# A change to a kernel

A Trainium2 kernel in raw Bass. Each change is traced through the code before it is run; then its result is given, and at the end why.

## The inputs

From the reference program:

~~~python
kernel_name = 'mk_early_fusion_d1_tok_img1024_r4_62aada'
~~~

The reference program's inputs, by name, type and shape:

~~~text
x: float32 [64, 3, 224, 224]
txt: float32 [64, 77, 256]
L0_tok_ln1_w: float32 [768]
L0_tok_W: float32 [256, 768]
L0_tok_ln2_w: float32 [256]
L0_attn_Wqkv: float32 [256, 768]
L0_attn_bqkv: float32 [768]
L0_attn_Wo: float32 [256, 256]
L0_attn_bo: float32 [256]
L0_attn_gamma: float32 [256]
L0_attn_beta: float32 [256]
L0_ffn_Wr: float32 [256, 8]
L0_ffn_W1: float32 [8, 256, 1024]
L0_ffn_W2: float32 [8, 1024, 256]
~~~

## The kernel

This version passes the check below. Parts that the changes do not touch are left out, as marked.

~~~python
import numpy as np
import concourse.bass as bass
import concourse.mybir as mybir
from contextlib import ExitStack
F32 = mybir.dt.float32
BF16 = mybir.dt.bfloat16
U32 = mybir.dt.uint32
ALU = mybir.AluOpType
ACT = mybir.ActivationFunctionType
AX = mybir.AxisListType
P = 128
D = 256
H, DH = 16, 16
HP = 32
NTXT = 77
HW = 14
NIMG = HW * HW
S = NIMG + NTXT
PD = 768
KP = PD // P
NE, FF = 8, 1024
GB = 4
NT = 2 * GB + 1
REM = S - 2 * P
IMG1 = NIMG - P
SB_ = 2 * P + 32
GC = GB * SB_
NQ = H // 4
PARTS = 3
KR = 6 * DH
# ... lines 31 to 38 left out
def at(g, per, k):
    return g * per + (max(k, 0) + 1)
def settle(eng, sem):
    eng.sem_inc(sem, 1)
# ... lines 43 to 53 left out
def build_program(nc, nb, chunk, cuts, patches_tok, patches_T, txt, ln1_w, WT, ln2_w, Wqkv, bqkv, Wo, bo,
                  gamma, beta, Wr, W1, W2, pe, rope, masks, tokens, out):
    ng = nb // GB
# ... lines 57 to 63 left out
    def sem(name):
        s = outer.enter_context(nc.semaphore(name))
        sems.append(s)
        return s
    phase_a(nc, sem, ng, cap, nslot, patches_tok, patches_T, txt, ln1_w, WT, ln2_w, Wqkv, bqkv, Wo, bo,
# ... lines 69 to 71 left out
def phase_a(nc, sem, ng, cap, nslot, patches_tok, patches_T, txt, ln1_w, WT, ln2_w, Wqkv, bqkv, Wo, bo,
# ... lines 73 to 94 left out
    before = sb("before", [P, P], BF16)
# ... lines 96 to 98 left out
    pT = union[:, 0:2 * KP * NIMG].rearrange("p (r k n) -> p r k n", r=2, k=KP)
    ptok = union[:, 2 * KP * NIMG:2 * KP * NIMG + 2 * PD].rearrange("p (r n) -> p r n", r=2)
# ... lines 101 to 107 left out
    ve1 = sb("ve1", [P, 2 * GB])
    rs1 = sb("rs1", [P, 2 * GB])
# ... lines 110 to 113 left out
    hN = sb("hN", [P, NT, D])
# ... lines 115 to 131 left out
    Vbd = sb("Vbd", [P, GB, NQ, P])
# ... lines 133 to 137 left out
    O_sb = sb("O_sb", [P, NQ, 2 * GB * P + GB * 32])
# ... lines 139 to 184 left out
    pool_set = sem("pool_set")
    rows_set = sem("rows_set")
    settled = sem("settled")
# ... lines 188 to 190 left out
    def csem(name, dma=False):
        s = sem(name)
        credit.append((s, dma))
        return s
    ptok_in = [csem(f"ptok_in{i}", 1) for i in range(2)]
    pT_in = [csem(f"pT_in{i}", 1) for i in range(2)]
    txt_in = csem("txt_in", 1)
    ptok_used = csem("ptok_used")
    rs1_in, rs1_ready = csem("rs1_in"), csem("rs1_ready")
    rs2_in, rs2_ready = csem("rs2_in"), csem("rs2_ready")
    z_ready, z_used = csem("z_ready"), csem("z_used")
# ... lines 202 to 204 left out
    hN_taken = csem("hN_taken")
    xn_ready, xT_tr, xT_in = csem("xn_ready"), csem("xT_tr"), csem("xT_in")
    qkv_ready, qkv_used = csem("qkv_ready"), csem("qkv_used")
    rope_done = csem("rope_done")
    hi_ready, parts_ready = csem("hi_ready"), csem("parts_ready")
    vbd_ready = csem("vbd_ready")
    fill_ready = csem("fill_ready")
    fill_dve, fill_act = csem("fill_dve"), csem("fill_act")
    cs_ready = csem("cs_ready")
    ct_ready = csem("ct_ready")
    cv_done, ca_done = csem("cv_done"), csem("ca_done")
    s_ready, p_ready = csem("s_ready"), csem("p_ready")
    r_ready, pr_ready = csem("r_ready"), csem("pr_ready")
    pv_done, av_ready, o_used = csem("pv_done"), csem("av_ready"), csem("o_used")
# ... lines 219 to 227 left out
    oh_ready, rk_ready, slot_ready = csem("oh_ready"), csem("rk_ready"), csem("slot_ready")
    outw = csem("outw", 1)
    scat = sem("scat")
    scattered = csem("scattered")
    filled = csem("filled", 1)
# ... lines 233 to 264 stand in the diff
            return s4[:, :, slots, :]
        return s4[:, :, slots[0]:slots[1] + 1:2, :]
    def max_rows(qd, i):
        src = b01[KR:KR + PARTS, i % 2 * 512:(i % 2 + 1) * 512].bitcast(BF16)
        dst = qh[KR:KR + PARTS, qd % 2, :, :].rearrange("p j (b n) -> p j b n", b=GB)
# ... lines 270 to 275 stand in the diff
        if t < 2 * GB:
            c0 = (t // 2) * SB_ + (t % 2) * P
            return ap[:, :, c0:c0 + P]
        return ap.rearrange("p f (b n) -> p f b n", b=GB)[:, :, :, 2 * P:SB_]
    @block.sync
    def _(sp):
        for s, dma in credit:
            sp.sem_inc(s, 16 if dma else 1)
        sp.dma_start(g1[:, :], ln1_w).then_inc(const_in, 16)
        sp.dma_start(A_sb[:, :, :], WT.rearrange("(k p) n -> p k n", p=P)).then_inc(const_in, 16)
        sp.dma_start(wqkv[:, :, :], Wqkv.rearrange("(k p) n -> p k n", p=P)).then_inc(const_in, 16)
        sp.dma_start(wo[:, :, :], Wo.rearrange("(k p) n -> p k n", p=P)).then_inc(const_in, 16)
        sp.dma_start(wr[:, :, :], Wr.rearrange("(k p) n -> p k n", p=P)).then_inc(const_in, 16)
        for dst, src in ((g2, ln2_w), (bq, bqkv), (bos, bo), (gam, gamma), (bet, beta)):
            sp.dma_start(dst[:, :], src.partition_broadcast(P)).then_inc(const_in, 16)
        sp.dma_start(pes[:, :, :], pe).then_inc(const_in, 16)
        sp.dma_start(rop[:, :, :, :], rope).then_inc(const_in, 16)
        sp.dma_start(msk[:, :], masks).then_inc(const_in, 16)
        sp.dma_start(tokr[:, :], tokens).then_inc(const_in, 16)
        sp.wait_ge(pool_set, 1)
        per = nslot // (NFILL * 4)
        assert per * NFILL * 4 == nslot and per <= P
# ... lines 298 to 304 stand in the diff
                sp.dma_start(out[bass.ds(g * GB + b, 1), 0:2 * P, :].rearrange("a (c p) d -> p (a c) d", p=P),
# ... lines 306 to 337 stand in the diff
            act.wait_ge(xT_tr, at(g, 9, t - 1))
            act.activation(xn[:, t % 2, :], hN[:, t, :], ACT.Identity, bias=nmN[:, t:t + 1],
                           scale=rsN[:, t:t + 1]).then_inc(xn_ready, 1)
        def x_tile_a(g, t):
            act.wait_ge(qkv_ready, at(g, 9, t - 1))
            act.wait_ge(xT_tr, at(g, 9, t + 1))
# ... lines 344 to 350 stand in the diff
                last = act.activation(part(t, x, high), src.unsqueeze(2).broadcast_to([P, 2, 2, P]), ACT.Copy)
            last.then_inc(hi_ready, 1)
        def t_tile_a(g, t):
            act.wait_ge(wo_ready, at(g, 9, t))
            act.wait_ge(aT_ready, at(g, 9, t + 1))
# ... lines 356 to 364 left out
                if 1 <= s < NT + 1:
                    x_tile_a(g, s - 1)
                if 3 <= s < NT + 3:
                    x_tile_b(g, s - 3)
        def c_rows(g, qd, i):
# ... lines 370 to 380 stand in the diff
                for b in range(GB):
                    last = act.activation(dst[:, :, b], src[:, :, b], ACT.Copy)
                last.then_inc(fill_act, 1)
        def o_out(g, qd, b):
            act.wait_ge(av_ready, at(g, 16, qd * GB + b + 1))
            act.activation(O_sb[:, qd, b * 2 * P:(b + 1) * 2 * P], b7[:, 0:2 * P], ACT.Copy)
            act.activation(O_sb[:, qd, 2 * GB * P + 32 * b:2 * GB * P + 32 * b + REM], b7[:, 2 * P:S], ACT.Copy
                           ).then_inc(o_used, 1)
        def attn(g, nxt, emb):
            if nxt:
                act.wait_ge(z_ready, at(g + 1, 8, 8))
                act.wait_ge(ptok_used, at(g + 1, 8, 8))
            act.wait_ge(qkv_used, at(g, 9, 9))
            for b in range(GB):
                for j in range(4):
                    last = act.activation(Vbd[32 * j:32 * j + 32, b, :, 32 * j:32 * j + DH + 1],
# ... lines 397 to 404 stand in the diff
                for b in range(GB):
                    for j in range(4):
                        n = (qd * GB + b) * 4 + j
                        act.wait_ge(s_ready, at(g, 64, n + 1))
                        act.wait_ge(pv_done, at(g, 16, (n - PRING) // 4 + 1 if n >= PRING else 0))
# ... lines 410 to 418 stand in the diff
                    act.wait_ge(r_ready, at(g, 16, m + 1))
                    act.wait_ge(av_ready, at(g, 16, m - 1 if m >= 2 else 0))
                    act.activation(probr[:, m % 2, :], b6[:, 0:S], ACT.Exp,
                                   scale=float(DH) ** -0.5).then_inc(pr_ready, 1)
                if qd + 1 < NQ:
                    c_rows(g, qd + 1, 2)
# ... lines 425 to 434 stand in the diff
                if nxt and 1 <= s < NT + 1:
                    x_tile_a(g + 1, s - 1)
                if 1 <= s < NT + 1:
                    t_tile_a(g, s - 1)
                if nxt and 3 <= s < NT + 3:
# ... lines 440 to 459 stand in the diff
        attn(ng - 1, False, False)
    @block.gpsimd
    def _(pool):
        pool.memset(pay[:, 0:4, 0:ROW - 1], 0.0)
        pool.memset(pay[:, 0:4, ROW - 1:ROW], BIG).then_inc(pool_set, 1)
# ... lines 465 to 471 left out
        pool.memset(hN[:, :, :], 0.0)
# ... lines 473 to 475 left out
        pool.memset(base[:, :], 0.0).then_inc(pool_set, 1)
        pool.wait_ge(pool_set, 2)
        for m in (idf, idb):
            pool.affine_select(out=m[:, :], in_=m[:, :], compare_op=ALU.not_equal, fill=1.0, base=0,
                               pattern=[[-1, P]], channel_multiplier=1)
        pool.affine_select(out=before[:, :], in_=before[:, :], compare_op=ALU.is_gt, fill=0.0, base=0,
                           pattern=[[1, P]], channel_multiplier=-1)
        for b in range(GB):
            last = pool.affine_select(out=fromb[:, b, :], in_=fromb[:, b, :], compare_op=ALU.is_ge, fill=0.0,
                                      base=-32 * b, pattern=[[1, P]], channel_multiplier=0)
        last.then_inc(pool_set, 1)
        pool.wait_ge(const_in, 16 * NCONST)
        pool.wait_ge(pool_set, 3)
        pool.tensor_scalar(V[:, 2 * GB, :, DH], V[:, 2 * GB, :, DH], msk[:, 0:1], 1.0, ALU.mult, ALU.mult
                           ).then_inc(pool_set, 1)
        ex = Chain(pool, p_stepE, 8)
        xx = Chain(pool, p_stepX, 3 * NT)
        tt = Chain(pool, p_stepT, 2 * NT)
# ... lines 494 to 504 stand in the diff
            if 2 <= p < GB + 2:
                for i in (2 * (p - 2), 2 * (p - 2) + 1):
                    r = tile_rows(i)
                    pool.wait_ge(zn_ready, at(g, 8, i + 1))
                    if i == 0:
                        pool.wait_ge(hN_taken, at(g, 1, 0))
                    ex.link(pool.tensor_tensor(zz[0:r, i % 4, :], zz[0:r, i % 4, :], g2[0:r, :], ALU.mult))
                    pool.tensor_tensor(hN[0:r, i, :], zz[0:r, i % 4, :], pes[0:r, i % 2, :], ALU.add
                                       ).then_inc(emb_ready, 1)
            if p == NE_STEPS - 1:
                ex.end()
# ... lines 516 to 521 stand in the diff
            kind = 2 if t == 2 * GB else t % 2
            x4 = qks[:, t % 2, :].rearrange("p (s a m) -> p s a m", s=4, a=2)
            r4 = rot[:, :].rearrange("p (s a m) -> p s a m", s=4, a=2)
            x3 = qks[:, t % 2, :].rearrange("p (s d h) -> p s d h", s=8, d=DH // 2)
            def table(i, n):
# ... lines 527 to 535 left out
        def attn(g, nxt, emb):
            tt.start(g)
            pool.wait_ge(hN_taken, at(g, 1, 1))
            pool.wait_ge(filled, for_dma(0, 0, NFILL))
            pool.wait_ge(scattered, at(g, 1, 0))
            pool.wait_ge(outw, for_dma(g, 8, 0))
            for t in range(NT):
                x, h = pay[:, t, 0:D], hC[:, t, :]
                settle(pool, settled)
                tt.link(pool.tensor_scalar(x, h, mvC[:, t, 0:1], rsC[:, t:t + 1], ALU.subtract, ALU.mult))
                pool.tensor_tensor(h, h, bet[:, :], ALU.add)
                tt.link(pool.tensor_tensor(x, x, bos[:, :], ALU.add))
                pool.sem_inc(xb_ready, 1)
            tt.end()
            if nxt:
                xx.start(g + 1)
            for s in range(NT + 7):
                if nxt and 2 <= s < NT + 2:
                    rope_tile(g + 1, s - 2)
                if 2 <= s < NT + 2:
                    t = s - 2
                    inv_sqrt(rsA[:, t:t + 1], veA[:, t:t + 1], 1, rsA_in, rsA_ready, at(g, 9, t + 1))
# ... lines 558 to 563 stand in the diff
                xx.end()
            if emb:
                for p in range(NT + 7 - TAIL, NE_STEPS):
                    e_step(g + 2, p)
            pool.wait_ge(slot_ready, at(g, 1, 1))
            settle(pool, settled)
            for t in range(NT):
                pool.indirect_dma_start(out=xe, out_offset=bass.IndirectOffsetOnAxis(ap=slotu[:, t:t + 1], axis=0),
                                        in_=pay[:, t, :], in_offset=None, bounds_check=nslot - 1,
                                        oob_is_err=False).then_inc(scat, 16)
            pool.wait_ge(scat, 16 * NT * (g + 1))
            pool.sem_inc(scattered, 1)
# ... lines 576 to 581 left out
        with pool.Fori(0, ng - 2) as g:
            attn(g, True, True)
        attn(ng - 2, True, False)
        attn(ng - 1, False, False)
    @block.vector
    def _(dve):
        ce = Chain(dve, v_stepE, 6 * GB + 2)
        cx = Chain(dve, v_stepX, 2 * NT + 2)
# ... lines 590 to 596 stand in the diff
        dve.memset(kh[KR:P, :, :, :], 0.0).then_inc(rows_set, 1)
        dve.wait_ge(rows_set, 1)
        for r in range(2):
            ones_rows = kh[KR:KR + PARTS, r, :, :].rearrange("p j (b n) -> p j b n", b=GB)
            dve.memset(ones_rows[:, :, :, 0:S], 1.0)
        dve.wait_ge(const_in, 16 * NCONST)
        for k in range(KP):
            last = dve.tensor_scalar(A_sb[:, k, :], A_sb[:, k, :], g1[:, k:k + 1], None, ALU.mult)
        last.then_inc(A_ready, 1)
        dve.wait_ge(cs_ps, 1)
# ... lines 607 to 613 stand in the diff
                for c in range(2):
                    r = tile_rows(c)
                    dve.wait_ge(ptok_in[c], for_dma(g, 4, p + 1))
                    pt = ptok[0:r, c, :].rearrange("p (a n) -> p a n", a=2)
                    dve.bn_stats(st[0:r, c, 0:6], pt[:, 0, :])
                    dve.bn_stats(st[0:r, c, 6:12], pt[:, 1, :]).then_inc(ptok_used, 1)
                dve.wait_ge(ptok_used, at(g, 8, 2 * p + 2))
                settle(dve, settled)
                for c in range(2):
                    r = tile_rows(c)
                    last = dve.bn_aggr(mv1[0:r, 2 * p + c, :], st[0:r, c, :])
                ce.link(last)
# ... lines 626 to 631 stand in the diff
                    r = tile_rows(i)
                    zi = zz[0:r, i % 4, :]
                    dve.wait_ge(emb_ready, at(g, 8, i - 3))
                    dve.wait_ge(z_ready, at(g, 8, i + 1))
                    dve.scalar_tensor_tensor(zi, csum[0:r, :], nm1[0:r, i:i + 1], z_ps[i % 2][0:r, :],
# ... lines 637 to 640 left out
                settle(dve, settled)
                for i in (2 * q, 2 * q + 1):
                    r = tile_rows(i)
                    last = dve.bn_aggr(mv2[0:r, i, :], st2[0:r, i % 2, :])
                ce.link(last)
                dve.wait_ge(rs1_ready, at(g, GB, q + 1))
                for i in (2 * q, 2 * q + 1):
                    last = dve.tensor_scalar(ve2[:, i:i + 1], mv2[:, i, 1:2], rs1[:, i:i + 1], rs1[:, i:i + 1],
# ... lines 649 to 652 left out
            if 2 <= p < GB + 2:
# ... lines 654 to 656 left out
                ce.link(dve.tensor_tensor(rs2[:, pair], rp2[:, pair], rs1[:, pair], ALU.mult))
                for i in (2 * q, 2 * q + 1):
                    r = tile_rows(i)
# ... lines 660 to 662 left out
            if p >= 3:
                q = p - 3
                if q == 0:
                    dve.wait_ge(txt_in, for_dma(g, 8, 8))
                dve.wait_ge(emb_ready, at(g, 8, 2 * q + 2))
                for t in (2 * q, 2 * q + 1) + ((2 * GB,) if p == NE_STEPS - 1 else ()):
                    last = dve.bn_stats(stN[:, t, :], hN[:, t, :])
            if p == NE_STEPS - 1:
                ce.link(last)
                settle(dve, settled)
                for t in range(NT):
                    last = dve.bn_aggr(mvN[:, t, :], stN[:, t, :])
                ce.link(last)
                dve.tensor_scalar(veN[:, :], mvN[:, :, 1], EPS, None, ALU.add).then_inc(rsN_in, 1)
# ... lines 677 to 682 stand in the diff
            dve.scalar_tensor_tensor(nmN[:, :], mvN[:, :, 0], -1.0, rsN[:, :], ALU.mult, ALU.mult
                                     ).then_inc(nmN_ready, 1)
        def x_bias(g, t):
            dve.wait_ge(qkv_ready, at(g, 9, t + 1))
            dve.wait_ge(parts_ready, at(g, 9, t - 1))
# ... lines 688 to 696 left out
            ins.then_inc(qkv_used, 1)
        def x_parts(g, t):
            dve.wait_ge(hi_ready, at(g, 9, t + 1))
            dve.wait_ge(parts_ready, at(g, 9, t))
            sides = []
            for x, high, mid, low in ((0, Q_HIGH[0], Q_MID, Q_LOW), (1, K_HIGH[0], K_MID, K_LOW)):
                cols = slice(x * D, (x + 1) * D)
                sides.append((qks[:, t % 2, cols].rearrange("p (s n) -> p s n", s=2),
# ... lines 705 to 714 left out
            last.then_inc(parts_ready, 1)
# ... lines 716 to 723 left out
        def t_res(g, t):
# ... lines 725 to 731 left out
            settle(dve, settled)
# ... lines 733 to 740 left out
        def t_stats(g, t):
            dve.wait_ge(h2_ready, at(g, 9, t + 1))
            ctn.link(dve.bn_stats(stB[:, :], pay[:, t, 0:D]))
            settle(dve, settled)
# ... lines 745 to 751 left out
        def take(g):
            dve.wait_ge(xn_ready, at(g, 9, 9))
            dve.tensor_copy(hC[:, :, :], hN[:, :, :])
            dve.tensor_copy(mvC[:, :, :], mvN[:, :, :])
            cx.link(dve.tensor_copy(rsC[:, :], rsN[:, :]))
            dve.sem_inc(hN_taken, 1)
# ... lines 758 to 764 left out
                    x_parts(g, s - 3)
            take(g)
            cx.end()
        def attn(g, nxt, emb):
            if nxt:
# ... lines 770 to 784 stand in the diff
                ca.link(dve.scalar_tensor_tensor(csr[:, :, :], mt, -1.0, cs[:, :, :, 0], ALU.mult, ALU.subtract))
                ca.link(dve.tensor_copy(cs[:, :, :, 1], csr[:, :, :]))
                ca.link(dve.tensor_tensor(cs[:, :, :, 2], csr[:, :, :], cs[:, :, :, 1], ALU.subtract))
                dve.sem_inc(cs_ready, 1)
                for i in (0, 1, 3):
                    dve.wait_ge(ct_ready, at(g, 5 * NQ, 5 * qd + i + 1))
                    dst, src = max_rows(qd, i)
                    if i:
                        dve.tensor_copy(dst, src).then_inc(cv_done, 1)
                    else:
                        for j in range(4):
                            last = dve.tensor_copy(dst[:, j], src[:, j])
                        last.then_inc(cv_done, 1)
            ca.end()
            ctn.start(g)
            if nxt:
                cx.start(g + 1)
            for s in range(NT + 7):
                if s < NT:
                    t_norm(g, s)
                if nxt and 2 <= s < NT + 2:
                    if s == 2:
                        dve.wait_ge(av_ready, at(g, 16, 16))
# ... lines 808 to 811 left out
                if nxt and 3 <= s < NT + 3:
# ... lines 813 to 815 left out
                if 4 <= s < NT + 4:
                    t_stats(g, s - 4)
                if 5 <= s < NT + 5:
                    t_y(g, s - 5)
                if nxt and s == TAIL:
# ... lines 821 to 826 stand in the diff
            route_1(g)
            if emb:
                e_step(g + 2, GB)
            route_2(g)
            if emb:
                for p in range(GB + 1, NE_STEPS):
                    e_step(g + 2, p)
        def route_1(g):
            cr.start(g)
            dve.wait_ge(lg_ready, at(g, 9, 9))
            settle(dve, settled)
# ... lines 838 to 840 left out
            settle(dve, settled)
# ... lines 842 to 891 left out
        with dve.Fori(0, ng - 2) as g:
            attn(g, True, True)
        attn(ng - 2, True, False)
        attn(ng - 1, False, False)
    @block.tensor
    def _(pe_):
        mm = pe_.matmul
        pe_.wait_ge(A_ready, 1)
        pe_.wait_ge(pool_set, 4)
# ... lines 901 to 904 left out
        def e_pair(g, b):
            if b == 0:
                pe_.wait_ge(qkv_used, at(g, 9, 0))
            for c in range(2):
                i, r = 2 * b + c, tile_rows(c)
                if c == 0:
                    pe_.wait_ge(pT_in[b % 2], for_dma(g, 2, b // 2 + 1))
                pe_.wait_ge(z_used, at(g, 8, i - 1))
                for k in range(KP):
                    last = mm(z_ps[c][0:r, :], pT[:, b % 2, k, c * P:c * P + r], A_sb[:, k, :],
                              start=(k == 0), stop=(k == KP - 1))
                last.then_inc(z_ready, 1)
# ... lines 917 to 919 left out
        def x_transpose(g, t):
            pe_.wait_ge(xn_ready, at(g, 9, t + 1))
            pe_.wait_ge(xT_in, at(g, 9, t))
# ... lines 923 to 925 left out
        def x_project(g, t):
            pe_.wait_ge(xT_in, at(g, 9, t + 1))
            pe_.wait_ge(qkv_used, at(g, 9, t))
# ... lines 929 to 932 left out
                          start=(k == 0), stop=(k == 1))
            last.then_inc(qkv_ready, 1)
        def run(g):
            for s in range(NT + 3):
                if 1 <= s < NT + 1:
# ... lines 938 to 958 stand in the diff
                    for j in range(4):
                        h = 4 * qd + j
                        rows = par[:, t, 2 * x + h // 8, :, :].rearrange("p s n -> p (s n)")
                        first = (Q_PAIR, K_PAIR)[x] * P
                        to = slice((4 * x + j) * P, (4 * x + j + 1) * P)
# ... lines 964 to 975 stand in the diff
                    for b in range(GB):
# ... lines 977 to 982 stand in the diff
            elif i == 4:
                pe_.wait_ge(ca_done, at(g, 2 * NQ, 2 * qd + 1))
            elif i > 1:
                pe_.wait_ge(cv_done, at(g, 3 * NQ, 3 * qd + i - 1))
            dst = b01[KR:KR + PARTS, i % 2 * 512:(i % 2 + 1) * 512].bitcast(BF16)
            for k in range(4 if i == 0 else 2 * GB):
                last = pe_.transpose(dst[:, k * P:(k + 1) * P], cs[:, 2 * GB, k, :] if i == 0 else cs[:, k, i - 1, :],
                                     idb[:, :])
            last.then_inc(ct_ready, 1)
        def score_unit(g, qd, b, j):
            n = (qd * GB + b) * 4 + j
            pe_.wait_ge(p_ready, at(g, 64, n - 1))
            if b == 0:
                if j % 2 == 0:
                    pe_.wait_ge(cv_done, at(g, 3 * NQ, 3 * qd + 2 + j // 2))
                else:
                    pe_.wait_ge(ca_done, at(g, 2 * NQ, 2 * qd + 1 + j // 2))
# ... lines 1000 to 1011 left out
        def value_unit(g, qd, b, c):
# ... lines 1013 to 1021 left out
                              start=(c == 0), stop=False, skip_group_check=True)
                if c == 1:
                    last.then_inc(pv_done, 1)
            else:
                pe_.wait_ge(pr_ready, at(g, 16, m + 1))
# ... lines 1027 to 1037 stand in the diff
                pe_.wait_ge(s_, at(g, 9, 0))
            pe_.wait_ge(z_used, at(g + 1, 8, 8) if nxt else at(g + 1, 8, 0))
            pe_.wait_ge(slot_ready, at(g, 1, 0))
# ... lines 1041 to 1055 stand in the diff
                        max_turn(g, qd + 1, 0)
                        max_turn(g, qd + 1, 1)
                    score_rem(g, qd, b)
                for c in range(3):
                    value_unit(g, qd, GB - 1, c)
                    if qd + 1 < NQ:
                        max_turn(g, qd + 1, 2 + c)
            pe_.wait_ge(cv_done, at(g, 3 * NQ, 3 * NQ))
            pe_.wait_ge(ca_done, at(g, 2 * NQ, 2 * NQ))
            pe_.wait_ge(p_ready, at(g, 64, 64))
            pe_.wait_ge(pr_ready, at(g, 16, 16))
            for s in range(NT + 7):
                if nxt and 1 <= s < NT + 1:
                    x_transpose(g + 1, s - 1)
                if s < NT:
# ... lines 1071 to 1074 left out
                    for qd in range(NQ):
# ... lines 1076 to 1094 left out
                if nxt and 1 <= s < NT + 1:
# ... lines 1096 to 1103 left out
                if 6 <= s < NT + 6:
                    t = s - 6
                    pe_.wait_ge(yT_in, at(g, 9, t + 1))
                    for k in range(2):
                        last = mm(lg_ps[:, t, :], yTs[:, k * P:(k + 1) * P], wr[:, k, :], start=(k == 0), stop=(k == 1))
# ... lines 1109 to 1114 stand in the diff
            mm(rk_ps, onesb[:, :], ctb[:, :, :].rearrange("p t e -> p (t e)"), start=False, stop=False,
               skip_group_check=True)
            for b in range(GB):
                mm(rk_ps[:, 2 * GB * NE:NT * NE], fromb[:, b, :], pairb[:, b, :], start=False, stop=(b == GB - 1),
                   skip_group_check=True)
# ... lines 1120 to 1125 stand in the diff
        attn(ng - 2, True, False)
        attn(ng - 1, False, False)
    ctx.close()
def phase_b(nc, sem, cap, ntok, chunk, cuts, xe, W1, W2, out_rows):
    ctx = ExitStack()
# ... lines 1131 to 1137 left out
    offs = [sum(cuts[:i]) for i in range(NC)]
# ... lines 1139 to 1153 left out
    def csem(name, dma=False):
        s = sem(name)
        credit.append((s, dma))
# ... lines 1157 to 1161 left out
    id_ready, id_zero, settled = sem("id_ready"), sem("id_zero"), sem("out_settled")
# ... lines 1163 to 1168 left out
    def _(sp):
        for s, dma in credit:
            sp.sem_inc(s, 16 if dma else 1)
        def weights(expert, buf):
            sp.dma_start(w1[:, buf, :, :], W1[bass.ds(expert, 1), :, :].rearrange("a (k p) n -> p (a k) n", p=P)
                         ).then_inc(w_in[buf], 16)
            sp.dma_start(w2[:, buf, :, :], W2[bass.ds(expert, 1), :, :].rearrange("a (k p) n -> p (a k) n", p=P)
                         ).then_inc(w_in[buf], 16)
        def pair(e2, last):
            for c in range(UN):
                sp.wait_ge(ob_ready, at(e2, UN * NC, (c - RB + 1) * NC if c >= RB else 0))
                settle(sp, settled)
                for i in range(NC):
                    sp.dma_start(rows[0:cuts[i], c % RB, i, :],
                                 xe[bass.ds(e2 * (2 * cap) + (c * chunk + offs[i]), cuts[i]), :]).then_inc(rows_in[c % RB], 16)
                if c == 0:
                    weights(e2 * 2 + 1, 1)
                if c == nch and not last:
                    sp.wait_ge(o_ready, at(e2, UN * NC, nch * NC))
                    settle(sp, settled)
                    weights(e2 * 2 + 2, 0)
        weights(0, 0)
        with sp.Fori(0, NE // 2 - 1) as e2:
# ... lines 1192 to 1194 left out
    def _(pool):
        pool.memset(idf[:, :], 0.0).then_inc(id_zero, 1)
        pool.wait_ge(id_zero, 1)
        pool.affine_select(out=idf[:, :], in_=idf[:, :], compare_op=ALU.not_equal, fill=1.0, base=0,
                           pattern=[[-1, P]], channel_multiplier=1).then_inc(id_ready, 1)
        with pool.Fori(0, NE // 2) as e2:
            for c in range(UN):
                pool.wait_ge(ob_ready, at(e2, UN * NC, (c + 1) * NC))
                settle(pool, settled)
                for i in range(NC):
                    pool.indirect_dma_start(
                        out=out_rows, out_offset=bass.IndirectOffsetOnAxis(ap=idx[0:cuts[i], c % RB, i:i + 1], axis=0),
# ... lines 1207 to 1211 left out
    def _(dve):
# ... lines 1213 to 1235 left out
        with dve.Fori(0, NE // 2) as e2:
# ... lines 1237 to 1245 left out
    def _(act):
        def turn(e2, c):
# ... lines 1248 to 1251 left out
        with act.Fori(0, NE // 2) as e2:
            turn(e2, 0)
            for c in range(UN):
                for f in range(0, KF, 2):
# ... lines 1256 to 1259 left out
                    if f == 2 and c + 1 < UN:
                        turn(e2, c + 1)
    @block.tensor
    def _(pe_):
        mm = pe_.matmul
        pe_.wait_ge(id_ready, 1)
        def turn(e2, c):
# ... lines 1267 to 1274 left out
        with pe_.Fori(0, NE // 2) as e2:
            turn(e2, 0)
            for c in range(UN):
# ... lines 1278 to 1281 left out
                for f in range(KF):
# ... lines 1283 to 1288 left out
                    if f == 1 and c + 1 < UN:
                        turn(e2, c + 1)
# ... lines 1291 to 1300 left out
def host_constants():
# ... lines 1302 to 1308 left out
    pe[:IMG1, 1] = pos[P:]
# ... lines 1310 to 1315 left out
    valid = (row % 32 < REM).astype(np.float32)
# ... lines 1317 to 1327 left out
_ORDER = ["patches_tok", "patches_T", "txt", "ln1_w", "WT", "ln2_w", "Wqkv", "bqkv", "Wo", "bo",
          "gamma", "beta", "Wr", "W1", "W2", "pe", "rope", "masks", "tokens"]
def lay_out(i):
# ... lines 1331 to 1337 left out
    a = {
        "patches_tok": p, "patches_T": p.reshape(nb, NIMG, KP, P).transpose(0, 3, 2, 1),
        "txt": i["txt"], "ln1_w": np.asarray(i["L0_tok_ln1_w"]).reshape(KP, P).T, "WT": np.asarray(i["L0_tok_W"]).T,
# ... lines 1341 to 1346 left out
def kernel(**inputs):
# ... lines 1348 to 1350 left out
    nb = arrays["txt"].shape[0]
# ... lines 1352 to 1358 left out
~~~

## The check

Each version is built for the chip and then run in the instruction-level simulator with its race detector on. The run must end, and the outputs must be finite and agree with the reference within bounds. A version can fail by a data race, a semaphore race, a deadlock, NaN or inf, wrong values, a read of memory that it has not written, or a refusal by the build. The simulator fills memory that was never written with NaN and refuses most reads of bytes that still belong to an earlier tile. The race detector takes semaphore waits and drains, with what follows from them, as order. Queue order serves between TensorE's matmuls and transposes, except in the row-tile case below; on another engine it does not order a compute instruction's write after an earlier compute instruction's read, whatever the distance. It also counts as data races, when nothing orders them, two engines on one PSUM bank and 32-partition quadrant, reads included; two matmuls from different row tiles of one tiling mode into one bank and quadrant; and two Pool instructions in which different Q7 cores both read or both write the same 16 partitions, the cores being counted from each operand's start partition. A wait on an engine's compute instruction covers its earlier compute instructions. Most reads of SBUF or PSUM bytes last written under another tensor's name are refused, padding included.

## Change 1, to the kernel above

~~~diff
--- before.py
+++ after.py
@@ -233,32 +233,43 @@
     v_stepE, v_stepX, v_stepA, v_stepT, v_stepR = (csem("v_step" + c) for c in "EXATR")
     p_stepX, p_stepT, p_stepE = csem("p_stepX"), csem("p_stepT"), csem("p_stepE")
     NFILL = 39
+    NWARM, NWARM0 = 1, 4
     NE_STEPS = GB + 3
     TAIL = NT + 3
+    PATCH_STEPS = (5, 8, 11, 13)
     NCONST = 14
     NWARM = 2
-    fills = [("turn", 2 * GB)]
-    for b in range(GB):
-        fills += [("turn", 2 * b), ("turn", 2 * b + 1)]
-        fills += [("max", j, t) for j in range(4) for t in (2 * b, 2 * b + 1)]
-    fills += [("max", j, 2 * GB) for j in range(4)]
+    maxima = [[("max", 0, j, t) for j in range(4) for t in (2 * b, 2 * b + 1)] for b in range(GB)]
+    rem_maxima = [("max", 0, j, 2 * GB) for j in range(4)]
+    early = [("turn", 0, t) for t in (2 * GB, *range(2 * GB))]
+    fills = early + sum(maxima, []) + rem_maxima
+    for qd in range(1, NQ):
+        fills += [("turn", qd, t) for t in (2 * GB, 0, 1)]
+        for b in range(GB):
+            for i, (_, _, j, t) in enumerate(maxima[b]):
+                fills.append(("max", qd, j, t))
+                if b + 1 < GB and i % 3 == 1 and i < 6:
+                    fills.append(("turn", qd, 2 * b + 2 + i // 3))
+        fills += [("max", qd, j, 2 * GB) for _, _, j, _ in rem_maxima]
     NF = len(fills)
-    FILL_UNITS = 13
-    by_act = [f[0] == "turn" and f[1] % 2 == 0 for f in fills]
+    NFQ = NF // NQ
+    by_act = [f[0] == "turn" and (f[1] == 0 or f[2] % 2 == 0) for f in fills]
     NF_ACT = sum(by_act)
     NF_DVE = NF - NF_ACT
+    FILL_UNITS = 13
     block = ctx.enter_context(nc.Block())
     def for_dma(g, per, k):
         return at(g, per, k) * 16
-    def fill_turned(qd, k):
-        t = fills[k][1]
+    def quad_fills(qd, unit=None):
+        ks = range(len(early) if qd == 0 else qd * NFQ, (qd + 1) * NFQ)
+        return [k for k in ks if unit is None or k % NFQ * FILL_UNITS // NFQ == unit]
+    def fill_turned(k):
+        _, qd, t = fills[k]
         src = b01[0:KR, k % 2 * 512:(k % 2 + 1) * 512].bitcast(BF16)
         dst = hat[0:KR, qd % 2].rearrange("p x j n -> p (x j) n")
         if t < 2 * GB:
             return tile_cols(dst, t), src.rearrange("p (f n) -> p f n", f=8)
         return tile_cols(dst, t), src.rearrange("p (f b n) -> p f b n", f=8, b=GB)
-    def fill_unit(k):
-        return k * FILL_UNITS // NF
     def part(t, x, slots):
         s4 = par[:, t, 2 * x:2 * x + 2, :, :]
         if isinstance(slots, int):
@@ -270,6 +281,9 @@
         if i == 0:
             return dst[:, :, :, 2 * P:SB_], src[:, 0:4 * P].rearrange("p (j b n) -> p j b n", j=4, b=GB)
         return dst[:, i - 1, :, 0:2 * P], src.rearrange("p (b n) -> p b n", b=GB)
+    def early_fills(s):
+        n = NT + 7 - TAIL
+        return [k for k in range(len(early)) if k * n // len(early) == s - TAIL]
     def tile_rows(i):
         return P if i % 2 == 0 else IMG1
     def tile_cols(ap, t):
@@ -298,7 +312,48 @@
         for i in range(NFILL):
             sp.dma_start(xe[i * per * 4:(i + 1) * per * 4, :].rearrange("(p r) n -> p r n", r=4),
                          pay[0:per, 0:4, :]).then_inc(filled, 16)
-        def attn(g, nxt, emb):
+        def pT_load(g, b):
+            if b >= 2:
+                sp.wait_ge(z_ready, at(g, 8, 2 * (b - 1)))
+                settle(sp, settled)
+            sp.dma_start(pT[:, b % 2, :, :], patches_T[bass.ds(g * GB + b, 1), :, :, :]
+                         .rearrange("a p k n -> p (a k) n")).then_inc(pT_in[b % 2], 16)
+        def ptok_load(g, b):
+            if b >= 1:
+                sp.wait_ge(ptok_used, at(g, 8, 2 * b))
+                settle(sp, settled)
+            for c in range(2):
+                r = tile_rows(c)
+                sp.dma_start(ptok[0:r, c, :], patches_tok[bass.ds(g * GB + b, 1), c * P:c * P + r, :]
+                             .rearrange("a p n -> p (a n)")).then_inc(ptok_in[c], 16)
+        def text_loads(g):
+            sp.wait_ge(hN_taken, at(g, 1, 0))
+            settle(sp, settled)
+            for b in range(GB):
+                sp.dma_start(hN[IMG1:P, 2 * b + 1, :], txt[bass.ds(g * GB + b, 1), 0:P - IMG1, :]
+                             .rearrange("a p d -> p (a d)")).then_inc(txt_in, 16)
+                sp.dma_start(hN[32 * b:32 * b + REM, 2 * GB, :], txt[bass.ds(g * GB + b, 1), P - IMG1:NTXT, :]
+                             .rearrange("a p d -> p (a d)")).then_inc(txt_in, 16)
+        def loads(g):
+            if g == 1:
+                sp.wait_ge(ptok_used, at(g, 8, 0))
+                sp.wait_ge(z_ready, at(g, 8, 0))
+            ptok_load(g, 0)
+            pT_load(g, 0)
+            pT_load(g, 1)
+            ptok_load(g, 1)
+            text_loads(g)
+            for b in (2, 3):
+                ptok_load(g, b)
+                pT_load(g, b)
+        def attn(g, emb):
+            if emb:
+                sp.wait_ge(av_ready, at(g, 16, 16))
+                settle(sp, settled)
+                ptok_load(g + 2, 0)
+                pT_load(g + 2, 0)
+                pT_load(g + 2, 1)
+                ptok_load(g + 2, 1)
             sp.wait_ge(h2_ready, at(g, 9, 9))
             settle(sp, settled)
             for b in range(GB):
@@ -306,32 +361,21 @@
                              pay[:, 2 * b:2 * b + 2, 0:D]).then_inc(outw, 16)
                 sp.dma_start(out[bass.ds(g * GB + b, 1), 2 * P:S, :].rearrange("a p d -> p (a d)"),
                              pay[32 * b:32 * b + REM, 2 * GB, 0:D]).then_inc(outw, 16)
-        with sp.Fori(0, ng) as g:
-            attn(g, True, True)
+            if emb:
+                text_loads(g + 2)
+                for b in (2, 3):
+                    ptok_load(g + 2, b)
+                    pT_load(g + 2, b)
+        sp.wait_ge(pool_set, 2)
+        loads(0)
+        loads(1)
+        with sp.Fori(0, ng - 2) as g:
+            attn(g, True)
+        for g in (ng - 2, ng - 1):
+            attn(g, False)
         sp.wait_ge(outw, 16 * at(ng, 8, 0))
     @block.scalar
     def _(act):
-        def patch_loads(g, b, c):
-            i = 2 * b + c
-            if c == 0:
-                act.wait_ge(z_ready, at(g, 8, 2 * (b - 1) if b >= 2 else 0))
-                act.dma_start(pT[:, b % 2, :, :], patches_T[bass.ds(g * GB + b, 1), :, :, :]
-                              .rearrange("a p k n -> p (a k) n")).then_inc(pT_in[b % 2], 16)
-            act.wait_ge(ptok_used, at(g, 8, i - 1 if i >= 2 else 0))
-            act.dma_start(ptok[0:tile_rows(i), c, :], patches_tok[bass.ds(g * GB + b, 1), c * P:c * P + tile_rows(i), :]
-                          .rearrange("a p n -> p (a n)")).then_inc(ptok_in[c], 16)
-        def text_loads(g):
-            act.wait_ge(hN_taken, at(g, 1, 0))
-            for b in range(GB):
-                act.dma_start(hN[IMG1:P, 2 * b + 1, :], txt[bass.ds(g * GB + b, 1), 0:P - IMG1, :]
-                              .rearrange("a p d -> p (a d)")).then_inc(txt_in, 16)
-                act.dma_start(hN[32 * b:32 * b + REM, 2 * GB, :], txt[bass.ds(g * GB + b, 1), P - IMG1:NTXT, :]
-                              .rearrange("a p d -> p (a d)")).then_inc(txt_in, 16)
-        def loads(g):
-            text_loads(g)
-            for b in range(GB):
-                for c in range(2):
-                    patch_loads(g, b, c)
         def x_norm(g, t):
             if t == 0:
                 act.wait_ge(nmN_ready, at(g, 1, 1))
@@ -344,7 +388,7 @@
             act.activation(xTs[:, t % 2, :], xT_ps, ACT.Copy).then_inc(xT_in, 1)
         def x_tile_b(g, t):
             if t == 0:
-                act.wait_ge(fill_ready, at(g, NF * NQ, 0))
+                act.wait_ge(fill_ready, at(g, NF, 0))
             act.wait_ge(rope_done, at(g, 9, t + 1))
             for x, high in ((0, Q_HIGH), (1, K_HIGH)):
                 src = qks[:, t % 2, x * D:(x + 1) * D].rearrange("p (s n) -> p s n", s=2)
@@ -370,11 +414,9 @@
             act.wait_ge(ct_ready, at(g, 5 * NQ, 5 * qd + i + 1))
             dst, src = max_rows(qd, i)
             act.activation(dst, src, ACT.Copy).then_inc(ca_done, 1)
-        act_fills = [k for k in range(NF) if by_act[k]]
-        def turned(g, qd, i):
-            k = act_fills[i]
-            act.wait_ge(fill_ready, at(g, NF * NQ, qd * NF + k + 1))
-            dst, src = fill_turned(qd, k)
+        def turned(g, k):
+            act.wait_ge(fill_ready, at(g, NF, k + 1))
+            dst, src = fill_turned(k)
             if len(dst.shape) == 3:
                 act.activation(dst, src, ACT.Copy).then_inc(fill_act, 1)
             else:
@@ -397,8 +439,6 @@
                                           V[32 * b:32 * b + 32, 2 * GB, j:H:4, :], ACT.Copy)
             last.then_inc(vbd_ready, 1)
             act.wait_ge(oT_ready, at(g, 9, 0))
-            for i in range(NF_ACT):
-                turned(g, 0, i)
             c_rows(g, 0, 2)
             c_rows(g, 0, 4)
             for qd in range(NQ):
@@ -410,9 +450,9 @@
                         act.activation(prob[:, n % PRING, :, :], scp[n % 2][:, :, 0:S], ACT.Exp,
                                        scale=float(DH) ** -0.5).then_inc(p_ready, 1)
                         if qd + 1 < NQ:
-                            for i in range(NF_ACT):
-                                if fill_unit(act_fills[i]) == 4 * b + j:
-                                    turned(g, qd + 1, i)
+                            for k in quad_fills(qd + 1, 4 * b + j):
+                                if by_act[k]:
+                                    turned(g, k)
                         if j == 2 and b >= 1:
                             o_out(g, qd, b - 1)
                     m = qd * GB + b
@@ -425,10 +465,6 @@
                 o_out(g, qd, GB - 1)
                 if qd + 1 < NQ:
                     c_rows(g, qd + 1, 4)
-            if emb:
-                act.wait_ge(av_ready, at(g, 16, 16))
-                for c in range(2):
-                    patch_loads(g + 2, 0, c)
             for s in range(NT + 7):
                 if nxt and s < NT:
                     x_norm(g + 1, s)
@@ -440,20 +476,14 @@
                     x_tile_b(g + 1, s - 3)
                 if 6 <= s < NT + 6:
                     t_tile_b(g, s - 6)
-                if emb and s == TAIL + 1:
-                    for c in range(2):
-                        patch_loads(g + 2, 1, c)
-            if emb:
-                text_loads(g + 2)
-                for b in range(2, GB):
-                    for c in range(2):
-                        patch_loads(g + 2, b, c)
+                if nxt and s >= TAIL:
+                    for k in early_fills(s):
+                        turned(g + 1, k)
             act.wait_ge(lsh_ready, at(g, 1, 1))
             act.activation(lsh[:, :, :], lsh[:, :, :], ACT.Exp).then_inc(le_ready, 1)
-        act.wait_ge(pool_set, 2)
-        loads(0)
         run(0)
-        loads(1)
+        for k in range(len(early)):
+            turned(0, k)
         with act.Fori(0, ng - 2) as g:
             attn(g, True, True)
         attn(ng - 2, True, False)
@@ -494,11 +524,12 @@
         def inv_sqrt(dst, src, n, need, made, value):
             pool.wait_ge(need, value)
             pool.tensor_tensor(dst, src, neghalf[0:dst.shape[0], 0:n], ALU.pow).then_inc(made, 1)
+        def e_patches(g, p):
+            if p < GB:
+                inv_sqrt(rs1[:, 2 * p:2 * p + 2], ve1[:, 2 * p:2 * p + 2], 2, rs1_in, rs1_ready, at(g, GB, p + 1))
         def e_step(g, p):
             if p == 0:
                 ex.start(g)
-            if p < GB:
-                inv_sqrt(rs1[:, 2 * p:2 * p + 2], ve1[:, 2 * p:2 * p + 2], 2, rs1_in, rs1_ready, at(g, GB, p + 1))
             if 1 <= p < GB + 1:
                 q = p - 1
                 inv_sqrt(rp2[:, 2 * q:2 * q + 2], ve2[:, 2 * q:2 * q + 2], 2, rs2_in, rs2_ready, at(g, GB, q + 1))
@@ -516,6 +547,7 @@
                 inv_sqrt(rsN[:, :], veN[:, :], NT, rsN_in, rsN_ready, at(g, 1, 1))
         def e_stage(g):
             for p in range(NE_STEPS):
+                e_patches(g, p)
                 e_step(g, p)
         def rope_tile(g, t):
             pool.wait_ge(qkv_used, at(g, 9, t + 1))
@@ -558,6 +590,8 @@
                 if 4 <= s < NT + 4:
                     t = s - 4
                     inv_sqrt(pay[:, t, D + 1:D + 2], veB[:, t:t + 1], 1, rsB_in, rsB_ready, at(g, 9, t + 1))
+                if emb and s in PATCH_STEPS:
+                    e_patches(g + 2, PATCH_STEPS.index(s))
                 if emb and s >= TAIL:
                     e_step(g + 2, s - TAIL)
             if nxt:
@@ -590,7 +624,6 @@
         ca = Chain(dve, v_stepA, 4 * 4)
         ctn = Chain(dve, v_stepT, 7 * NT)
         cr = Chain(dve, v_stepR, 0)
-        dve_fills = [k for k in range(NF) if not by_act[k]]
         dve.memset(mv1[:, :, :], 1.0)
         dve.memset(mv2[:, :, :], 1.0)
         dve.memset(qh[KR:P, :, :, :], 0.0)
@@ -607,7 +640,7 @@
         dve.tensor_copy(csum[:, :], b6[:, 0:D]).then_inc(csum_ready, 1)
         dve.wait_ge(csum_ready, 1)
         dve.wait_ge(pool_set, 4)
-        def e_step(g, p):
+        def e_patches(g, p):
             if p == 0:
                 ce.start(g)
             if p < GB:
@@ -626,6 +659,7 @@
                 pair = slice(2 * p, 2 * p + 2)
                 dve.tensor_scalar(ve1[:, pair], mv1[:, pair, 1], EPS, None, ALU.add).then_inc(rs1_in, 1)
                 ce.link(dve.tensor_scalar(nm1[:, pair], mv1[:, pair, 0], -1.0, None, ALU.mult))
+        def e_step(g, p):
             if 1 <= p < GB + 1:
                 q = p - 1
                 for i in (2 * q, 2 * q + 1):
@@ -677,6 +711,7 @@
                 ce.end()
         def e_stage(g):
             for p in range(NE_STEPS):
+                e_patches(g, p)
                 e_step(g, p)
         def x_shift(g):
             dve.wait_ge(rsN_ready, at(g, 1, 1))
@@ -770,15 +805,17 @@
                 x_shift(g + 1)
             ca.start(g)
             for qd in range(NQ):
-                for i, k in enumerate(dve_fills):
-                    dve.wait_ge(fill_ready, at(g, NF * NQ, qd * NF + k + 1))
+                for k in quad_fills(qd):
+                    if by_act[k]:
+                        continue
+                    dve.wait_ge(fill_ready, at(g, NF, k + 1))
                     if fills[k][0] == "turn":
-                        dst, src = fill_turned(qd, k)
+                        dst, src = fill_turned(k)
                         dve.tensor_copy(dst, src).then_inc(fill_dve, 1)
                     else:
-                        _, j, t = fills[k]
+                        _, _, j, t = fills[k]
                         dve.tensor_reduce(mxs[:, j, t:t + 1], mxp[:, k % 2, 0:S], AX.X, ALU.max).then_inc(fill_dve, 1)
-                dve.wait_ge(fill_dve, at(g, NQ * NF_DVE, (qd + 1) * NF_DVE))
+                dve.wait_ge(fill_dve, at(g, NF_DVE, (qd + 1) * NFQ - sum(by_act[:(qd + 1) * NFQ])))
                 dve.wait_ge(ct_ready, at(g, 5 * NQ, 5 * qd))
                 mt = mxs[:, :, :].rearrange("p j t -> p t j")
                 ca.link(dve.tensor_scalar(cs[:, :, :, 0], mt, -1.0, None, ALU.mult))
@@ -821,6 +858,8 @@
                     dve.wait_ge(h2_ready, at(g, 9, 9))
                     take(g + 1)
                     cx.end()
+                if emb and s in PATCH_STEPS:
+                    e_patches(g + 2, PATCH_STEPS.index(s))
                 if emb and s >= TAIL:
                     e_step(g + 2, s - TAIL)
             ctn.end()
@@ -938,21 +977,21 @@
                     x_transpose(g, s - 1)
                 if 1 <= s < NT + 1:
                     x_project(g, s - 1)
-        def wait_fills(g, qd, k):
-            pe_.wait_ge(fill_act, at(g, NQ * NF_ACT, qd * NF_ACT + sum(by_act[:k])))
-            pe_.wait_ge(fill_dve, at(g, NQ * NF_DVE, qd * NF_DVE + k - sum(by_act[:k])))
-        def fill(g, qd, k):
-            if k == 0:
-                pe_.wait_ge(cv_done, at(g, 3 * NQ, 3 * qd))
-                pe_.wait_ge(ca_done, at(g, 2 * NQ, 2 * qd))
-            if k >= 2:
+        def wait_fills(g, k):
+            pe_.wait_ge(fill_act, at(g, NF_ACT, sum(by_act[:k])))
+            pe_.wait_ge(fill_dve, at(g, NF_DVE, k - sum(by_act[:k])))
+        def fill(g, k):
+            if k % NFQ == 0:
+                pe_.wait_ge(cv_done, at(g, 3 * NQ, 3 * (k // NFQ)))
+                pe_.wait_ge(ca_done, at(g, 2 * NQ, 2 * (k // NFQ)))
+            if k % NFQ >= 2:
                 n = k - 2
                 if by_act[n]:
-                    pe_.wait_ge(fill_act, at(g, NQ * NF_ACT, qd * NF_ACT + sum(by_act[:n + 1])))
+                    pe_.wait_ge(fill_act, at(g, NF_ACT, sum(by_act[:n + 1])))
                 else:
-                    pe_.wait_ge(fill_dve, at(g, NQ * NF_DVE, qd * NF_DVE + n + 1 - sum(by_act[:n + 1])))
+                    pe_.wait_ge(fill_dve, at(g, NF_DVE, n + 1 - sum(by_act[:n + 1])))
             if fills[k][0] == "turn":
-                t = fills[k][1]
+                _, qd, t = fills[k]
                 dst = b01[:, k % 2 * 512:(k % 2 + 1) * 512].bitcast(BF16)
                 settle(pe_, settled)
                 for x in range(2):
@@ -964,12 +1003,12 @@
                         pe_.transpose(dst[0:4 * DH, to], rows[:, h % 8:SLOTS * P:8], idb[:, :])
                         last = pe_.transpose(dst[4 * DH:6 * DH, to], rows[:, first + h % 8:first + 2 * P:8], idb[:, :])
             else:
-                _, j, t = fills[k]
+                _, qd, j, t = fills[k]
                 q, kk = qh[0:KR, qd % 2, j], kh[0:KR, qd % 2, j]
                 if t < 2 * GB:
                     b = t // 2
                     if j == 0 and t % 2 == 0:
-                        wait_fills(g, qd, k)
+                        wait_fills(g, k)
                     last = mm(mxp[:, k % 2, 0:S], q[:, b * SB_ + t % 2 * P:b * SB_ + (t % 2 + 1) * P],
                               kk[:, b * SB_:b * SB_ + S], start=True, stop=True)
                 else:
@@ -977,6 +1016,12 @@
                         last = mm(mxp[32 * b:32 * b + 32, k % 2, 0:S], q[:, b * SB_ + 2 * P:(b + 1) * SB_],
                                   kk[:, b * SB_:b * SB_ + S], start=True, stop=True)
             last.then_inc(fill_ready, 1)
+        def early_fill(g, k):
+            if k == 0:
+                pe_.wait_ge(xT_in, at(g, 9, 9))
+                pe_.wait_ge(qkv_used, at(g, 9, 9))
+                pe_.wait_ge(parts_ready, at(g, 9, 9))
+            fill(g, k)
         def max_turn(g, qd, i):
             if i == 0:
                 pe_.wait_ge(cs_ready, at(g, NQ, qd + 1))
@@ -1027,11 +1072,8 @@
                 mm(b7[:, 0:S], Vbd[:, b, qd, :], probr[:, m % 2, :], start=False, stop=True, skip_group_check=True
                    ).then_inc(av_ready, 1)
         def attn(g, nxt, emb):
-            for s_ in (qkv_used, xT_in):
-                pe_.wait_ge(s_, at(g, 9, 9))
-            pe_.wait_ge(parts_ready, at(g, 9, 9))
-            for k in range(NF):
-                fill(g, 0, k)
+            for k in quad_fills(0):
+                fill(g, k)
             for i in range(5):
                 max_turn(g, 0, i)
             for s_ in (aT_in, wo_used, yT_in, an_ready):
@@ -1041,15 +1083,14 @@
             pe_.wait_ge(vbd_ready, at(g, 1, 1))
             for qd in range(NQ):
                 pe_.wait_ge(p_ready, at(g, 64, 16 * qd - 1))
-                for _ in range(NWARM):
+                for _ in range(NWARM if qd else NWARM0):
                     mm(scp[0][:, 0, :], idf[:, :], wqkv[:, 0, 0:512], start=True, stop=True)
                 for b in range(GB):
                     for j in range(4):
                         score_unit(g, qd, b, j)
                         if qd + 1 < NQ:
-                            for k in range(NF):
-                                if fill_unit(k) == 4 * b + j:
-                                    fill(g, qd + 1, k)
+                            for k in quad_fills(qd + 1, 4 * b + j):
+                                fill(g, k)
                         if b >= 1 and j < 3:
                             value_unit(g, qd, b - 1, j)
                     if qd + 1 < NQ and b == GB - 1:
@@ -1109,6 +1150,9 @@
                     last.then_inc(lg_ready, 1)
                 if emb and s >= TAIL:
                     e_pair(g + 2, s - TAIL)
+                if nxt and s >= TAIL:
+                    for k in early_fills(s):
+                        early_fill(g + 1, k)
             pe_.wait_ge(oh_ready, at(g, 1, 1))
             mm(rk_ps, before[:, :], ohb[:, :, :].rearrange("p t e -> p (t e)"), start=True, stop=False,
                skip_group_check=True)
@@ -1120,6 +1164,8 @@
             mm(tot_ps, onesb[:, :], totb[:, :], start=True, stop=True).then_inc(rk_ready, 1)
         e_stage(0)
         run(0)
+        for k in range(len(early)):
+            early_fill(0, k)
         e_stage(1)
         with pe_.Fori(0, ng - 2) as g:
             attn(g, True, True)
~~~

### Trace

1. Hunks in order.
   - Constants: `NWARM, NWARM0 = 1, 4`, `PATCH_STEPS`, and one global fill list with `NFQ`, `quad_fills`, `early_fills`.
   - SP: takes over all of ACT's patch and text loads (pT, ptok, hN; `ptok_in`, `pT_in`, `txt_in`).
   - ACT: loses the loads. `turned` uses global indices, and the early turns of group g+1 run in the tail.
   - Pool and DVE: `e_patches` is split from `e_step` and runs at `PATCH_STEPS`.
   - DVE: the fill loop uses `quad_fills`.
   - PE: `fill(g, k)` uses global k, `early_fill` runs in the tail, and the warm count becomes `NWARM if qd else NWARM0`.

2. Constants. `NWARM = 2` further down overrides the 1, so the warm count is 4 for qd 0 and 2 afterwards. The warm matmuls write `scp[0]`, from `idf` and `wqkv`, after the same `p_ready` wait. Only the number of repeats changes.

3. Fill counts.
   - qd 0 has 9 turns + 32 maxima + 4 remainders = 45.
   - Each later qd has 3 turns, 32 maxima, 3·2 interleaved turns (i = 1 and 4) and 4 remainders = 45. So NF = 180 and NFQ = 45.
   - ACT takes 9 + 3·5 = 24 and DVE takes 156.
   - `quad_fills(0)` is 9..44. The units k%45·13//45 run 0..12, inside the sixteen units 4b+j.

4. Does the odd NFQ break the ping-pong at a quad boundary? k = 44 uses half 0, k = 45 half 1, k = 46 half 0. At k = 45 PE waits `cv_done` for 3 and `ca_done` for 2. `cv_done` comes after DVE's wait on `fill_dve` for all of qd 0, and both cover the max turns' evacuation. Both halves are free, and from k%NFQ = 2 the wait on k-2 takes over.

5. Can a max read a hat column not yet turned? At each `j == 0 and t % 2 == 0`, `wait_fills` waits for all earlier fills. In qd 1, k = 48 is the first max, after turns 8, 0 and 1. The turns of tiles 2 and 3 come inside b = 0's maxima, before b = 1's first wait. The remainder maxima follow b = 3's wait. Covered.

6. Early fills. `early_fills` has n = 4: s = 12 gives k 0,1,2; s = 13 gives 3,4; s = 14 gives 5,6; s = 15 gives 7,8. All nine appear. At k = 0 PE waits `xT_in`, `qkv_used` and `parts_ready` for 9. DVE's last `x_parts` is at s = 11, so the parts can be ready at s = 12. The hat slot 0 they write was last read by qd 2's scores, earlier on PE, and ACT waits `fill_ready`.

7. Could early fills hit the z tiles or pT? `z_ps` cannot lie in b01: the code before filled b01 for group 0 right after `e_stage(1)`, without waiting for its last `z_used`. pT spans all 128 partitions of `union`, while kh keeps persistent ones in rows KR up, set once, so hat does not share those bytes. Where the t-phase tiles of PSUM lie is in left-out lines; no verdict rests on it.

8. SP at start. `loads(0)`: `ptok_load(0, 1)` waits `ptok_used` ≥ 3, which DVE's `e_patches(0, 0)` gives. `text_loads(0)` waits `hN_taken` ≥ 1, the credit. `ptok_load(0, 2)` needs 5, and `pT_load(0, 2)` needs `z_ready` ≥ 3. All follow. `loads(1)`: its text waits `hN_taken` ≥ 2, given by `take(0)` at the end of DVE's `run(0)`, before `e_stage(1)` wants any patch. No cycle.

9. SP in the loop, g = 0, emb true. After `av_ready` it issues ptok(2,0), pT(2,0) and pT(2,1). ACT's removed waits on `z_ready` and `ptok_used` for b = 0 still hold through the chain: ACT's `attn` waits both for group g+1 before the exps that lead to `av_ready`. `ptok_load(2, 1)` then waits `ptok_used` ≥ at(2,8,2) = 19, given by DVE's `e_patches(2, 0)` at s = 5. Next come the wait on `h2_ready`, the out DMAs, `text_loads(g + 2)`, and only after them `ptok_load(g + 2, 2)`.

10. When can `text_loads(2)` pass? It opens with `sp.wait_ge(hN_taken, at(g, 1, 0))`, which is at(2,1,0) = 3. The credit gives 1 and `take(0)` gives 2. The third increment is `take(1)`. On DVE that stands under `if nxt and s == TAIL:` in `attn(0)`, and TAIL = NT + 3 = 12.

11. What does DVE need before s = 12? `PATCH_STEPS = (5, 8, 11, 13)`, so:
   - s = 5, p = 0: ptok b = 0, issued.
   - s = 8, p = 1: ptok b = 1, issued after the stats of p = 0.
   - s = 11, p = 2: `dve.wait_ge(ptok_in[c], for_dma(g, 4, p + 1))`, that is at(2,4,3)·16 = 12·16 = 192.

12. Who brings `ptok_in[0]` to 192? Credit 16, groups 0 and 1 bring 8·16, and group 2's b = 0 and b = 1 bring 32, so 176. The missing 16 is `ptok_load(2, 2)`, which stands behind `text_loads(2)` on SP. SP waits for `take(1)`, and `take(1)` stands at s = 12 on DVE, behind DVE's wait at s = 11. The only shown increment of `hN_taken` beyond the credit is in `take`. The cycle is closed and does not depend on timing. Once DVE stops, Pool stops too: its `e_patches(2, 2)` waits `rs1_in`, and PE and ACT later want x and route results.

13. Does the old arrangement explain why this is new? There ptok b = 2 was consumed inside `e_step(g + 2, 2)` at s = 14, after `take` at 12. The split moves that read to 11 while the SP order keeps the text load in front. ACT, which issued the loads before, is not in the new cycle.

14. Does the emb branch run at all? It is `Fori(0, ng - 2)` on every engine, and a loop written this way with group g+2 prefetch is expected to make at least one trip. The static prologue and the two last `attn` calls, both with emb False, do not meet the cycle.

15. Weighing. The fill renumbering and early fills close on the printed waits, apart from the hidden bank map. The SP–DVE cycle through `hN_taken` and `ptok_in` is certain on the first loop trip on every schedule. The forecast is a hang in `attn(0)`, with no earlier fault visible.

Verdict before the run: it deadlocks (chance of passing: 4 in 100).

### Result

The version deadlocked.

~~~text
DeadlockException: Deadlock detected!
simulate(): machine quiescent with 12 timeline(s) still parked — deadlock:
  Core 0: DVE waits for SP, SP waits for DVE.
  The program has branches, so an instruction said to be still to come may never run.
  Core 0: DVE is stuck at I-5316 (BNStats, kernel.py:651): ptok_in0 (Sem107) is 176 and must be >= 192. SP I-265 (DMACopy, kernel.py:327) adds 16 on each pass of its loop, and SP is stuck in that loop at I-348; 3 more instructions would add to it.
  Core 0: SP is stuck at I-348 (EventSemaphore, just before kernel.py:333): hN_taken (Sem124) is 2 and must be >= 3. DVE I-5357 (EventSemaphore, just before kernel.py:785) would add 1, but comes 26 instructions after I-5316, where DVE is stuck; 1 more instruction would add to it.
  Core 0: PE is stuck at I-10242 (EventSemaphore
~~~

## Trying a fix

Steps 10 to 12 found it: DVE's `ptok_in0`, 176 of 192, lacks `ptok_load(2, 2)`; SP's `hN_taken`, 2 of 3, lacks `take(1)`. Patch rows 2 must precede SP's text wait. Rows 3 move ahead of `z_ready` waits. The cut PE entry is unneeded.

~~~diff
--- before.py
+++ after.py
@@ -355,4 +355,5 @@
                 pT_load(g + 2, 1)
                 ptok_load(g + 2, 1)
+                ptok_load(g + 2, 2)
             sp.wait_ge(h2_ready, at(g, 9, 9))
             settle(sp, settled)
@@ -364,7 +365,7 @@
             if emb:
                 text_loads(g + 2)
-                for b in (2, 3):
-                    ptok_load(g + 2, b)
-                    pT_load(g + 2, b)
+                ptok_load(g + 2, 3)
+                pT_load(g + 2, 2)
+                pT_load(g + 2, 3)
         sp.wait_ge(pool_set, 2)
         loads(0)
~~~

The load for b = 2 now needs only `ptok_used` from DVE's step 8, so step 11 can finish and step 12 can run `take(g + 1)`. The load for b = 3 needs step 11 and `take`, both before step 13. Semaphore totals and buffers stay the same. The remaining risk is a fault the deadlock hid, in the early fills, the PSUM banks or the earlier second half of `pT`; a pass is still the likelier outcome. Chance of passing: 77 in 100.

The patched version passed the check.

The run confirms that the cycle is gone and shows no hidden fault; the patched version was not run on a chip. It cures the fault and keeps the whole change. "must precede" is too strong: 12 as the third of `PATCH_STEPS` would also put the read after `take`. "needs only `ptok_used`" omits SP's earlier `av_ready` wait. Moving patch 3 ahead of `pT_load(g + 2, 2)` was not tested alone.

## Why change 1 failed

A wait in a queue holds back all that stands behind it. A load may therefore not stand behind a wait whose increment its own consumer gives only after reading that load. The rule follows from the code's waits and SP's program order. Before the change, patch 2 was read at s = 14, after `take` at s = 12. The Trainium skill's page on debugging hangs names unsatisfiable waits as a cause, so a chip would hang too (not run).

The trace in hindsight. Steps 10 to 12 decided it and hold, and so does step 13 on what protected the kernel before. Recounted: 16 + 128 + 32 = 176, and 12·16 = 192. Step 14 guessed that the loop makes a trip; the message, with SP stuck inside its loop, settles that. Step 7's inference about `z_ps` and `union` rested on left-out lines, as did step 8's place of DVE's `e_stage(1)`; the patched version keeps those parts unchanged, and the check found no fault there in the simulator.

To carry over. When loads move to another engine's queue and their consumer moves earlier, list the waits in front of each load on the new queue, and check that none of them needs, directly or through other engines, something that the consumer's engine does only after it waits for that load.
